# A change to a kernel

A Trainium2 kernel in raw Bass. Each change is traced through the code before it is run; then its result is given, and at the end why.

## The inputs

From the reference program:

~~~python
kernel_name = 'mk_metaformer_d4_conv_nchw512_r4_8f98a1'
~~~

The reference program's inputs, by name, type and shape:

~~~text
x: float32 [2, 128, 48, 48]
L0_conv_gn_w: float32 [128]
L0_conv_gn_b: float32 [128]
L0_conv_qkv_w: float32 [384, 128, 3, 3]
L0_conv_qkv_b: float32 [384]
L0_conv_scale: float32 [8]
L0_conv_out_w: float32 [128, 128, 3, 3]
L0_conv_out_b: float32 [128]
L0_ffn_gate_w: float32 [128, 8]
L0_ffn_w1: float32 [8, 128, 512]
L0_ffn_b1: float32 [8, 512]
L0_ffn_w2: float32 [8, 512, 128]
L0_ffn_b2: float32 [8, 128]
L0_ffn_ln_g: float32 [128]
L0_ffn_ln_b: float32 [128]
L1_conv_Wq: float32 [16, 128]
L1_conv_bq: float32 [16]
L1_conv_Wk: float32 [16, 128]
L1_conv_bk: float32 [16]
L1_conv_Wv: float32 [128, 128]
L1_conv_bv: float32 [128]
L1_ffn_Wr: float32 [128, 8]
L1_ffn_br: float32 [8]
L1_ffn_W1: float32 [8, 128, 512]
L1_ffn_b1: float32 [8, 512]
L1_ffn_W2: float32 [8, 512, 128]
L1_ffn_b2: float32 [8, 128]
L2_conv_conv_w: float32 [32, 128, 1, 1]
L2_conv_conv_b: float32 [32]
L2_conv_conv_k_w: float32 [1, 2, 1, 1]
L2_conv_conv_k_b: float32 [1]
L2_conv_conv_k2_w: float32 [1, 2, 1, 1]
L2_conv_conv_k2_b: float32 [1]
L2_conv_conv_kernel_w: float32 [25, 1, 1, 1]
L2_conv_conv_kernel_b: float32 [25]
L2_conv_conv_kernel2_w: float32 [9, 1, 1, 1]
L2_conv_conv_kernel2_b: float32 [9]
L2_conv_adap_bias: float32 [32]
L2_conv_atrous_bias: float32 [32]
L2_conv_fuse_w: float32 [128, 64, 1, 1]
L2_conv_fuse_b: float32 [128]
L2_ffn_weight: float32 [128, 128]
L2_ffn_bias: float32 [128]
L3_conv_dw_w: float32 [128, 1, 3, 3]
L3_conv_dw_b: float32 [128]
L3_conv_bn1_g: float32 [128]
L3_conv_bn1_b: float32 [128]
L3_conv_bn1_m: float32 [128]
L3_conv_bn1_v: float32 [128]
L3_conv_pw_w: float32 [128, 128, 1, 1]
L3_conv_pw_b: float32 [128]
L3_conv_bn2_g: float32 [128]
L3_conv_bn2_b: float32 [128]
L3_conv_bn2_m: float32 [128]
L3_conv_bn2_v: float32 [128]
L3_ffn_router_w: float32 [128, 8]
L3_ffn_w1: float32 [8, 128, 256]
L3_ffn_w2: float32 [8, 256, 128]
L3_ffn_w3: float32 [8, 128, 256]
~~~

## The kernel

This version passes the check below. Parts that the changes do not touch are left out, as marked.

~~~python
import math
import concourse.bass as bass
from concourse import mybir
from concourse.alu_op_type import AluOpType as ALU
from contextlib import ExitStack
F32 = mybir.dt.float32
F32R = mybir.dt.float32r
BF16 = mybir.dt.bfloat16
I32 = mybir.dt.int32
ACT = mybir.ActivationFunctionType
AX = mybir.AxisListType
ds = bass.ds
B, C, H, W = 2, 128, 48, 48
ROWS = B * H
TR = 8
T = TR * W
NT = ROWS // TR
TB = H // TR
NTOK = ROWS * W
NC = NTOK // 128
CH = T // 128
PW = W + 2
PF = W + 4
NH, DH = 8, 16
E = 8
QY, QX = 3, 8
WY, WX = QY + 6, QX + 6
KEYS = WY * WX
# ... lines 29 to 36 left out
PARTS = {1: 2, 2: 3}
JUDGED = C + E
TILES = {top: (top * (NTOK // PARTS[top]) + E * 127) // 128 for top in (1, 2)}
SLOTS = {top: -(-TILES[top] // GROUP) * GROUP for top in (1, 2)}
# ... lines 41 to 43 left out
    def __init__(self, engine, semaphore):
        self.engine, self.semaphore, self.count = engine, semaphore, 0
# ... lines 46 to 50 left out
    def __init__(self, columns):
        self.at, n = {}, 0
        for name, width in columns:
            self.at[name] = (n, width)
            n += width
        self.width = n
# ... lines 57 to 60 left out
    ("earlier", 128), ("tile_number", SLOTS[2]), ("order", E), ("lower", E * E),
# ... lines 62 to 74 left out
    def __init__(self, nc, name):
        self.nc, self.name, self.sems, self.ctx = nc, name, [], ExitStack()
    def sb(self, name, shape, dt=F32):
        return self.ctx.enter_context(self.nc.sbuf_tensor(f"{self.name}_{name}", shape, dt))
# ... lines 79 to 99 left out
def layer_norm(nc, P, name, X, eps, out, loads=()):
    HELD = 4
# ... lines 102 to 105 left out
        scale, shift = s.sb("scale", [128, NC]), s.sb("shift", [128, NC])
        normed = [s.sb(f"normed{u}", [128, CH, C]) for u in range(HELD)]
        turned = [s.ps(f"turned{u}") for u in range(2)]
# ... lines 109 to 221 left out
                pool.tensor_scalar(tables_rounded[1][0:1, :, :], P("scale", rows=1).rearrange("p (h a) -> p h a", a=1)
                                   .broadcast_to([1, NH, NQ]), -1.0, None, ALU.mult)
# ... lines 224 to 267 left out
def attention_layer(nc, P, high, low, wqkv_high, wqkv_low, wout, masks, query_side, V, Q, K, X, release, follow):
# ... lines 269 to 271 left out
    HELD = 3
    QS = 3
    with Stage(nc, "l0") as s:
        strip = [s.sb(f"strip{k}", [128, QY, W]) for k in range(2)]
        with ExitStack() as early:
            def of_early(n, shape, dt=F32):
                return early.enter_context(nc.sbuf_tensor(f"l0_{n}", shape, dt, side="right"))
            with ExitStack() as released:
                squares = [released.enter_context(nc.sbuf_tensor(f"l0_squares{m}", [128, TR, W], F32, side="right")) for m in range(2)]
                factor = [released.enter_context(nc.sbuf_tensor(f"l0_factor{m}", [128, TR, W], F32, side="right")) for m in range(2)]
            queries = [of_early(f"queries{k}", [128, NH, 2, QY * W], F32R) for k in reversed(range(QS))][::-1]
            parts = [of_early(f"parts{k}", [128, 2, QY * W], F32R) for k in range(2)]
# ... lines 284 to 298 left out
        conv_ready, conv_used, skipped, step = map(s.sem, ("conv_ready", "conv_used", "skipped", "step"))
        squared, summed, inv_ready, factor_ready, scaled = (
            [s.sem(f"{n}{m}") for m in range(2)] for n in ("squared", "summed", "inv_ready", "factor_ready", "scaled"))
        prepared, weights_rounded, weights_split = map(s.sem, ("prepared", "weights_rounded", "weights_split"))
        zeroed = [s.sem(f"zeroed{k}") for k in range(QS)]
        queries_loaded = [s.sem(f"queries_loaded{k}") for k in range(QS)]
        parts_rounded, parts_split, keys_rounded, keys_split, values_staged = map(
            s.sem, ("parts_rounded", "parts_split", "keys_rounded", "keys_split", "values_staged"))
# ... lines 307 to 318 stand in the diff
        HALF = 14
        def rows_of(t):
# ... lines 321 to 326 left out
        def windows(image, n):
            at = n % UPS * 2
            first, second = (min(max(bx * QX - 3, 0), W - WX) for bx in (at, at + 1))
# ... lines 330 to 341 left out
        with nc.Block() as block:
            @block.sync
            def _(sp):
                for k in range(STRIPS):
# ... lines 346 to 350 left out
                    for h in range(NH):
                        part = slice(h * DH, (h + 1) * DH)
# ... lines 353 to 402 left out
            def _(pe):
# ... lines 404 to 464 left out
                def convolve_out(t):
                    b, i = t // TB, t % TB
                    pe.wait_ge(strip_split, b * SPI + min(i * TR + TR, H - 1) // QY + 1)
                    if t >= 2:
                        pe.wait_ge(out_used, t - 1)
                    for k, (tap, w, x) in enumerate(out_of):
# ... lines 471 to 476 stand in the diff
                        if t > 0:
                            pe.wait_ge(conv_used, (t - 1) * 3 + c + 1)
# ... lines 479 to 489 left out
                        turn(n - 2)
                pe.wait_ge(exped, UNITS)
# ... lines 492 to 498 stand in the diff
            def _(act):
                act.preload_act_table(ACT.Sqrt)
                def evacuate(t, c):
                    act.wait_ge(conv_ready, t * 3 + c + 1)
                    act.activation(images[c][:, rows_of(t), :], rows48(conv[c][:, 0:T]), ACT.Identity, bias=P("qkv_b", first=c, width=1)).then_inc(conv_used, 1)
                def root(m, t):
                    act.wait_ge(inv_ready[m], t + 1)
                    act.activation(squares[m][:, :, :], factor[m][:, :, :], ACT.Sqrt, scale=P("channel_scale")).then_inc(factor_ready[m], 1)
                def round_queries(k):
# ... lines 508 to 510 left out
                    act.activation(parts[k % 2][:, 0, :], strip_of(Q, k), ACT.Copy).then_inc(parts_rounded, 1)
                def round_strip(k):
                    act.wait_ge(o_stored, (k + 1) * UPS)
                    act.activation(padded_rows(high, k), strip[k % 2][:, :, :], ACT.Copy).then_inc(strip_rounded, 1)
# ... lines 515 to 545 left out
            def _(dve):
# ... lines 547 to 554 left out
                def scale(m, t):
# ... lines 556 to 596 left out
                for n in range(UNITS + 2):
# ... lines 598 to 600 left out
                        normalise(n - 1)
                    if n >= 2:
# ... lines 603 to 609 stand in the diff
class Programs:
    def __init__(self, *programs):
        self.due = []
        for number, program in enumerate(programs):
            self.advance(number, program)
    def advance(self, number, program):
        time = next(program, None)
        if time is not None:
            self.due.append((time, number, program))
    def run(self, until=math.inf):
        while self.due:
            entry = min(self.due, key=lambda entry: entry[0:2])
            if entry[0] >= until:
                return
            self.due.remove(entry)
            self.advance(*entry[1:])
    def alongside(self, program, until):
        for time in program:
            self.run(min(time, until))
        self.run(until)
class Engines:
    def __init__(self, **programs):
# ... lines 632 to 643 stand in the diff
    parts = PARTS[top]
    NP = NC // parts
    TP = NP // CH
    tiles = TILES[top]
    groups = SLOTS[top] // G
    HID = 256 if gated_unit else 512
    HC = HID // 128
    OWN = w_in.shape[1] // E
    SENT = 1.3 * NP * top
# ... lines 653 to 666 stand in the diff
    def begun(move):
        half = PACED // 2
        between = min((parts - 1) * tiles - 3, (first_move + parts * tiles - 5) // 2)
        if move < half:
# ... lines 671 to 677 left out
    both = range(parts)
    outputs = 2 if second else 1
    XIN, RING, HELD = 3, 4, 3
    tokens = [room[:, :, :].rearrange("p r w -> p (r w)")[:, b * NP * C:(b + 1) * NP * C].rearrange("p (n c) -> p n c", c=C) for b in both]
    rows, others, stats, total, apart, squared, var, shifted, inv_var, rstd, scale, shift = ({} for _ in range(12))
    logits, below_peak, left, near, place, pick, peak, best, behind, summed, weight, counted = ({} for _ in range(12))
    tiles_of, starts, ends, lower, slot, slot_at, past, passed, code, codes = ({} for _ in range(10))
    x_in, xg, own, gated, h, y, turned, x_turned, pre, out = ([] for _ in range(10))
    def allocate(b, sb):
# ... lines 687 to 705 left out
    def banks(for_turned, for_out):
        turned[:], out[:] = for_turned, for_out
    rows_turned, rows_copied, x_turned_ready, xg_ready, own_ready, pre_ready, gate_ready, h_ready, out_ready, y_ready, back_turned, added = map(
        s.sem, ("rows_turned", "rows_copied", "x_turned_ready", "xg_ready", "own_ready", "pre_ready", "gate_ready", "h_ready",
                "out_ready", "y_ready", "back_turned", "added"))
    measured, root_in, root_out, scale_ready, tokens_ready, kept_ready, picked, ranked, slots_ready, codes_ready, exp_in, exp_out, landed, mixing, step = (
# ... lines 712 to 718 stand in the diff
    def per_token(ap):
        return along(ap, E)
    def every(ap, n):
        return ap.rearrange("p (a e) -> p a e", a=1).broadcast_to([ap.shape[0], n, ap.shape[1]])
    def apart_placed(b):
        return b < led and turned_banks == 2
    def placed(b):
        return (out[1] if apart_placed(b) else turned[0])[:, 0:(NP + 1) * E]
    def of_group(tensor, i):
        return tensor[i * G * 128:(i + 1) * G * 128, :].rearrange("(a p) c -> p a c", p=128)
    def until(g):
        return g // groups * tiles + min((g % groups + 1) * G, tiles)
    def expert_of(engine, b):
# ... lines 732 to 737 left out
        def expert(m):
            first = next(iter(held))
            return (held[first] >> (3 * (m - first * G))) & (E - 1)
        return load, expert
# ... lines 742 to 748 stand in the diff
                if b > 0 and t == 0 and not apart_placed(b):
                    pe.wait_ge(slots_ready[b - 1], top)
                if n >= turned_banks:
                    pe.wait_ge(rows_copied, n - turned_banks + 1)
# ... lines 753 to 759 stand in the diff
                pe.wait_ge(slots_ready[b - 1], top)
            pe.matmul(placed(b), earlier[:, :], counted[b][:, :, :].rearrange("p n e -> p (n e)"), start=True, stop=False)
            for n in range(NP):
                last = pe.matmul(placed(b)[:, (n + 1) * E:].rearrange("p (n e) -> p n e", e=E), ones[:, :], every(counted[b][:, n, :], NP - n),
# ... lines 764 to 766 left out
            for r in range(-2, tiles + 2):
                yield expert_at[b] + r * COST
                n = b * tiles + r
                if 0 <= r + 2 < tiles:
# ... lines 771 to 773 left out
                    if n >= 0:
                        pe.wait_ge(xg_ready, n + 1)
                    pe.transpose(x_turned[n % 2][:, 0:128], x_in[g % XIN][:, a, :], P("identity")).then_inc(x_turned_ready, 1)
                if 0 <= r < tiles:
                    if n == 0 and led:
                        pe.wait_ge(slots_ready[led - 1], top)
                    pe.wait_ge(xg_ready, n + 1)
                    pe.wait_ge(own_ready, n + 1)
                    if n >= 2:
                        pe.wait_ge(h_ready, n - 2 + 1)
                    for c in range(4):
                        last = pe.matmul(pre[n % 2][:, c * 128:(c + 1) * 128], own[n % RING][:, c * 128:(c + 1) * 128], xg[n % RING][:, :],
                                         start=True, stop=True)
                    last.then_inc(pre_ready, 1)
                if 0 <= r - 2 < tiles:
# ... lines 789 to 798 left out
                    last.then_inc(out_ready, 1)
            for i in range(TP):
                yield fetched_at(b, i + 1) + (4 if b == parts - 1 else 8)
                n = b * TP + i
                if i == 0:
                    pe.wait_ge(slots_ready[parts - 1], top)
                if n >= 2:
                    pe.wait_ge(added, n - 1)
# ... lines 807 to 809 left out
                    pe.wait_ge(fetched[b][i], 16 * CH)
# ... lines 811 to 829 stand in the diff
                act.wait_ge(rows_turned, n + 1)
                act.activation(rows[b][:, t * CH:(t + 1) * CH, :].rearrange("p n c -> p (n c)"), turned[n % 2][:, 0:CH * JUDGED], ACT.Copy).then_inc(rows_copied, 1)
            yield judged_at[b] + 2.0
# ... lines 833 to 835 left out
            for j in range(NP):
# ... lines 837 to 839 left out
                last = act.activation(tokens[b][:, j, :], rows[b][:, j, 0:C], ACT.Identity, bias=shift[b][outputs - 1][:, j:j + 1],
                                      scale=scale[b][outputs - 1][:, j:j + 1])
                if j % CH == CH - 1:
                    last.then_inc(tokens_ready[b], 1)
            if second:
                yield judged_at[b] + 10.0
                act.wait_ge(tokens_ready[b], TP)
                for j in range(NP):
                    last = act.activation(rows[b][:, j, 0:C], rows[b][:, j, 0:C], ACT.Identity, bias=shift[b][0][:, j:j + 1],
                                          scale=scale[b][0][:, j:j + 1])
# ... lines 850 to 859 left out
            for r in range(-2, tiles + 3):
                yield expert_at[b] + r * COST + 0.1
                n = b * tiles + r
                if 0 <= r + 2 < tiles:
# ... lines 864 to 870 stand in the diff
                        if n >= HELD:
                            act.wait_ge(h_ready, n - HELD + 1)
                        act.activation(gated[n % HELD][:, :], pre[n % 2][:, 0:HID], act_func).then_inc(gate_ready, 1)
                    else:
                        if n >= HELD:
                            act.wait_ge(out_ready, n - HELD + 1)
                        for c in range(HC):
                            last = act.activation(h[n % HELD][:, c * 128:(c + 1) * 128], pre[n % 2][:, c * 128:(c + 1) * 128], act_func,
                                                  bias=own[n % RING][:, HID + c:HID + c + 1])
                        last.then_inc(h_ready, 1)
                if gated_unit and 0 <= r - 3 < tiles:
                    u, a = b * groups + (r - 3) // G, (r - 3) % G
                    act.wait_ge(out_ready, n - 3 + 1)
# ... lines 884 to 900 stand in the diff
                for n in range(t * CH, (t + 1) * CH):
                    last = dve.bn_stats(stats[b][:, n, :], rows[b][:, n, 0:C])
            last.then_inc(measured[b], 1)
            yield judged_at[b] + 1.0
# ... lines 905 to 944 left out
            else:
                dve.tensor_tensor(counted[b][:, 0:NP, :], pick[b][0][:, :, :], pick[b][1][:, :, :], ALU.add).then_inc(picked[b], 1)
# ... lines 947 to 953 stand in the diff
            link(dve.tensor_scalar(tiles_of[b][:, :], tiles_of[b][:, :], ROUND, None, ALU.subtract))
            link(dve.tensor_tensor(lower[b][:, :, :], every(tiles_of[b][:, :], E), P("lower").rearrange("p (a e) -> p a e", e=E), ALU.mult))
            link(dve.tensor_reduce(starts[b][:, :], lower[b][:, :, :], AX.X, ALU.add))
            link(dve.tensor_tensor(place[b][:, :, :], placed(b)[:, 0:NP * E].rearrange("p (n e) -> p n e", e=E), every(starts[b][:, :], NP), ALU.add))
            for k in range(top):
                link(dve.tensor_tensor(near[b][:, :, :], place[b][:, :, :], pick[b][k][:, :, :], ALU.mult))
# ... lines 960 to 966 stand in the diff
            link(dve.tensor_scalar(passed[b][:, :], passed[b][:, :], float(E - 1), None, ALU.min))
# ... lines 968 to 985 left out
            for r in range(-2, tiles + 2):
                yield expert_at[b] + r * COST + 0.2
                n = b * tiles + r
                if r == -2:
# ... lines 990 to 998 stand in the diff
                        dve.wait_ge(pre_ready, n + 2 - RING + 1)
                        if not gated_unit:
                            dve.wait_ge(h_ready, n + 2 - RING + 1)
                    dve.tensor_copy(own[(n + 2) % RING][:, :], w_in[:, ds(expert(r + 2) * OWN, OWN)]).then_inc(own_ready, 1)
                if gated_unit:
                    if 0 <= r < tiles:
                        dve.wait_ge(gate_ready, n + 1)
                        if n >= HELD:
                            dve.wait_ge(out_ready, n - HELD + 1)
                        dve.tensor_tensor(h[n % HELD][:, :], gated[n % HELD][:, :], pre[n % 2][:, HID:2 * HID], ALU.mult).then_inc(h_ready, 1)
                elif 0 <= r - 2 < tiles:
                    u, a = b * groups + (r - 2) // G, (r - 2) % G
                    dve.wait_ge(out_ready, n - 2 + 1)
# ... lines 1012 to 1014 left out
            for i in range(TP + 1):
# ... lines 1016 to 1030 left out
                    last.then_inc(mixing[b], 1)
                if i >= 1:
# ... lines 1033 to 1044 stand in the diff
                pool.wait_ge(tokens_ready[b], n // CH + 1)
            if n == 0 and k == 0:
                pool.wait_ge(slots_ready[b], top)
            pool.indirect_dma_start(slots[b], bass.IndirectOffsetOnAxis(ap=slot_at[b][k][:, n:n + 1], axis=0), tokens[b][:, n, :],
# ... lines 1049 to 1102 left out
    engines = Engines(tensor=tensor_program(nc.tensor), scalar=scalar_program(nc.scalar), vector=vector_program(nc.vector),
                      gpsimd=gpsimd_program(nc.gpsimd), sync=sync_program(nc.sync))
    def finish():
        with s:
            for b in range(led, parts):
                allocate(b, lambda n, shape, dt=F32: s.ctx.enter_context(nc.sbuf_tensor(n, shape, dt)))
# ... lines 1109 to 1115 left out
            turned[:], out[:], x_turned[:], pre[:] = ([s.ps(f"{n}{u}") for u in range(2)] for n in ("turned", "out", "x_turned", "pre"))
            with nc.Block() as block:
# ... lines 1118 to 1127 left out
                def _(pool):
                    engines.gpsimd.run()
# ... lines 1130 to 1136 stand in the diff
    GROUPS = KEYS // T
    GS = B * GROUPS
    PIECES = 5
    PC = 512
    VC = C + 2
    STK = 112
    LOW_K, LOW_Q = 64, 96
    SCORES = 2
# ... lines 1145 to 1153 stand in the diff
            with nc.Block() as block:
                @block.tensor
# ... lines 1156 to 1186 left out
        staged = [s.sb(f"staged{u}", [STK, T], F32R) for u in range(2)]
        peaks = s.sb("peaks", [128, CH, PIECES])
# ... lines 1189 to 1194 left out
        sampled = [s.ps(f"sampled{u}") for u in range(2)]
        scores = [s.ps(f"scores{u}") for u in range(SCORES)]
        mixed = [s.ps(f"mixed{c}") for c in range(CH)]
        turned = s.ps("turned")
        q_staged, sampled_ready, sampled_used, peaks_ready, peaks_turned, peaks_staged, scored, exped, mixed_ready, normed_ready, mix_turned, added, step = map(
# ... lines 1200 to 1207 stand in the diff
            yield from body(0, 0, 0, 0)
            with engine.Fori(0, GROUPS // 2 - 1) as i:
                for u in range(2):
                    yield from body(i * 2 + (1 + u), 1 - u, 0, 0)
# ... lines 1212 to 1225 stand in the diff
                pool.tensor_copy(staged[0][:, :], q[:, 0:T]).then_inc(q_staged, 1)
                def stage(g, u, b, after):
                    yield planned(g, -0.5)
                    if after is not None:
                        pool.wait_ge(scored, g * KC + SCORES)
                        pool.tensor_copy(staged[1 - u][:, :], q[:, ds((g + 1) * T, T)]).then_inc(q_staged, 1)
# ... lines 1232 to 1245 stand in the diff
                    pe.wait_ge(added, g + 1)
                    for c in range(CH):
                        last = pe.matmul(turned[0:32, c * 128:(c + 1) * 128], peak_parts[:, c, :], P("identity"), start=True, stop=True)
                    last.then_inc(peaks_turned, 1)
                def weigh(g, b, n):
                    pe.wait_ge(exped, g * KC + n + 1 + SCORES)
# ... lines 1252 to 1262 left out
                def body(g, u, b, after):
                    pe.wait_ge(peaks_staged, g + 1)
                    for n in range(KC):
                        yield planned(g, n)
                        pe.wait_ge(exped, g * KC + n + 1)
                        pe.matmul(scores[n % SCORES][:, 0:T], k[:, (b * KC + n) * 128:(b * KC + n + 1) * 128], staged[u][:, :],
                                  start=True, stop=True).then_inc(scored, 1)
# ... lines 1270 to 1280 stand in the diff
                pe.sem_inc(mixed_ready, RING)
                for piece in range(CH * PIECES):
                    sample(0, 0, 0, piece % PIECES, piece // PIECES)
# ... lines 1284 to 1287 left out
            def _(act):
                act.preload_act_table(ACT.Exp)
                act.sem_inc(exped, SCORES)
                def body(g, u, b, after):
                    for n in range(KC):
                        yield planned(g, n)
                        act.wait_ge(scored, g * KC + n + 1 + SCORES)
                        act.wait_ge(mixed_ready, g * KC + n + 1)
                        act.activation(probs[n % RING][:, :], scores[n % SCORES][:, 0:T], ACT.Exp).then_inc(exped, 1)
                following.engines.scalar.alongside(groups(act, body), END)
# ... lines 1298 to 1309 stand in the diff
                    dve.tensor_reduce(minus_peak[:, :], peaks[:, :, :], AX.X, ALU.max, negate=True).then_inc(peak_step, 1)
                    dve.wait_ge(peak_step, g * 2 + 1)
# ... lines 1312 to 1316 left out
                    dve.tensor_copy(staged[u][0:32, :], turned[0:32, 0:T]).then_inc(peaks_staged, 1)
                def normalise(g):
                    dve.wait_ge(mixed_ready, (g + 1) * KC + RING)
# ... lines 1320 to 1327 left out
                def add(g):
                    dve.wait_ge(mix_turned, g + 1 + 1)
                    dve.scalar_tensor_tensor(tile(X, g), rows48(turned[:, 0:T]), P("bv"), tile(X, g), ALU.add, ALU.add).then_inc(added, 1)
                def body(g, u, b, after):
                    before = not (isinstance(g, int) and g == 0)
                    yield planned(g, 0)
# ... lines 1334 to 1344 stand in the diff
                dve.sem_inc(peaks_turned, 1)
                dve.sem_inc(mix_turned, 1)
                dve.sem_inc(normed_ready, 1)
                dve.sem_inc(added, 2)
# ... lines 1349 to 1356 left out
def dynamic_conv(nc, P, XN, X):
    TAPS = 10
    CM = 32
    with Stage(nc, "dc") as s:
# ... lines 1361 to 1365 left out
        bias = s.sb("bias", [128, 1])
# ... lines 1367 to 1377 left out
        def copy_of_f(t, j):
            b, i = t // TB, t % TB
            row = b * PF + i * TR + 2
            first = 1 if j == 3 else 0
            return F[j * CM:(j + 1) * CM, row:row + TR, first + 2 - j:2 - j + W], first
        with nc.Block() as block:
            @block.gpsimd
            def _(pool):
                pool.memset(F[:, :, :], 0.0).then_inc(zeroed, 1)
                for b in range(B):
                    pool.wait_ge(f_rounded, b + 1)
                    image = slice(b * PF, (b + 1) * PF)
# ... lines 1390 to 1416 left out
            def _(act):
                act.preload_act_table(ACT.Relu)
                act.wait_ge(zeroed, 1)
                for t in range(NT):
                    act.wait_ge(pre_ready, t + 1)
                    for j in range(2):
                        target, first = copy_of_f(t, j)
# ... lines 1424 to 1562 left out
        image = lambda tensor, b: tensor[:, b * H:(b + 1) * H, :]
# ... lines 1564 to 1641 left out
def build(nc, x, params, masks, query_side, wqkv_in, wout_in, w1_0, w2_0, b2_0, w1_1, w2_1, b2_1, w13_3, w2_3, out):
    IN, OUT, BESIDE = E * (512 + 4), E * 512, E * C
    slots, results = ([nc.dram_tensor(f"{n}{b}", (SLOTS[2] * 128, C), F32, kind="Internal").ap() for b in range(max(PARTS.values()))] for n in ("slots", "results"))
    with ExitStack() as ctx:
        sb = lambda name, shape, dt=F32: ctx.enter_context(nc.sbuf_tensor(name, shape, dt))
        X = sb("X", [128, ROWS, W])
        U = sb("U", [128, ROWS, W])
        params_sb = sb("params_sb", [128, PARAMS.width])
        judge = {layer: sb(f"judge_{layer}", [128, JUDGED]) for layer in (0, 1, 3)}
        router_bias = sb("router_bias", [128, E])
        zeros = sb("zeros", [128, C])
        earlier, ones = (sb(n, [128, 128], BF16) for n in ("earlier", "ones"))
        loaded, conv_loaded, masks_loaded, loaded_0, loaded_1, loaded_3, slots_cleared = map(
            nc.alloc_semaphore, ("loaded", "conv_loaded", "masks_loaded", "loaded_0", "loaded_1", "loaded_3", "slots_cleared"))
        def P(name, rows=128, first=0, width=None):
            at, w = PARAMS[name]
            return params_sb[0:rows, at + first:at + first + (width or w - first)]
        def images(tensor):
            return tensor[:, :, :].rearrange("p (b r) w -> p b (r w)", b=B)
        with Stage(nc, "given") as s:
            parts = s.sb("parts", [128, 4, E])
# ... lines 1663 to 1684 left out
                    dve.tensor_copy(earlier[:, :], P("earlier"))
                    dve.tensor_copy(ones[:, :], P("ones"))
# ... lines 1687 to 1691 left out
        cleared = (slots_cleared, 16 * max(PARTS.values()))
        with ExitStack() as layer:
            lsb = lambda name, shape, dt=F32, side="left": layer.enter_context(nc.sbuf_tensor(name, shape, dt, side=side))
# ... lines 1695 to 1698 left out
            high, low, wqkv_high, wqkv_low = (lsb(name, shape, F32R) for name, shape in (
                ("high", [128, B * PW, PW]), ("low", [128, B * PW, PW]), ("wqkv_high", [128, 9, 3 * C]), ("wqkv_low", [128, 9, 3 * C])))
            with ExitStack() as given:
                wqkv, masks_in, side_in, full = (given.enter_context(nc.sbuf_tensor(name, shape, F32, side="right")) for name, shape in (
                    ("wqkv", [128, 27 * C]), ("masks_in", [1 + QY + QX, 9, KEYS]), ("side_in", [1 + QY + QX, NH, NQ]), ("full", [128, ROWS, W])))
                layer_norm(nc, P, "ln0", X, 1e-6, U, loads=[(wqkv[:, :], wqkv_in, conv_loaded), (flat(wout), wout_in, conv_loaded),
                                                            (masks_in[:, :, :], masks, masks_loaded), (side_in[:, :, :], query_side, masks_loaded)])
                group_norm(nc, P, U, high, low, full, wqkv[:, :], flat(wqkv_high), flat(wqkv_low), conv_loaded,
                           (masks_in, side_in), (masks_sb, query_side_sb), masks_loaded,
                           [(slots[b].rearrange("(a p) c -> p a c", p=128), zeros[:, :].rearrange("p (a c) -> p a c", a=1).broadcast_to([128, SLOTS[2], C]))
                            for b in range(max(PARTS.values()))], slots_cleared)
            convolved = layer.enter_context(ExitStack())
# ... lines 1711 to 1722 stand in the diff
            attention_layer(nc, P, high, low, wqkv_high, wqkv_low, wout, masks_sb, query_side_sb, U, Q, K, X, convolved.close, experts_1)
        with ExitStack() as until_3:
            in_b, out_b, beside_b = (until_3.enter_context(nc.sbuf_tensor(n, [128, width], F32)) for n, width in (
                ("in_b", IN), ("out_b", OUT), ("beside_b", BESIDE)))
# ... lines 1727 to 1738 stand in the diff
                return third
            attention(nc, P, U, X, experts_3)
            third.finish()
        layer_norm(nc, P, "ln4", X, 1e-6, U)
        dynamic_conv(nc, P, U, X)
        layer_norm(nc, P, "ln5", X, 1e-5, U)
# ... lines 1745 to 1751 stand in the diff
            with nc.Block() as block:
# ... lines 1753 to 1821 left out
        for part in "gbmv":
            values[f"bn{n}_{part}"] = column(g[f"L3_conv_bn{n}_{part}"])
    packed = np.zeros((128, PARAMS.width), f)
    for name, (at, width) in PARAMS.at.items():
# ... lines 1826 to 1831 left out
        for v, first in enumerate((0, block, length - block)):
# ... lines 1833 to 1882 left out
~~~

## The check

Each version is built for the chip and then run in the instruction-level simulator with its race detector on. The run must end, and the outputs must be finite and agree with the reference within bounds. A version can fail by a data race, a semaphore race, a deadlock, NaN or inf, wrong values, a read of memory that it has not written, or a refusal by the build. The simulator fills memory that was never written with NaN and refuses most reads of bytes that still belong to an earlier tile.

## Change 1, to the kernel above

~~~diff
--- before.py
+++ after.py
@@ -307,12 +307,19 @@
         scored, exped, v_turned, v_ready, mixed_ready, sums_inverted, own_ready, normed_ready, o_turned, o_stored, strip_rounded, strip_split = map(
             s.sem, ("scored", "exped", "v_turned", "v_ready", "mixed_ready", "sums_inverted", "own_ready", "normed_ready",
                     "o_turned", "o_stored", "strip_rounded", "strip_split"))
-        out_ready, out_used = map(s.sem, ("out_ready", "out_used"))
+        out_ready, out_used, out_step = map(s.sem, ("out_ready", "out_used", "out_step"))
         images = (Q, K, V)
-        END = 70.0
+        END = 12 * 6.2 + 2.0
         def x_ready(engine, n):
             engine.wait_ge(out_used, n + 1)
-        following, loads = follow(Lead(2, 11.6, 5.8, 2, END, 0, 1.3, fold_at=27.0), x_ready)
+        OC, STEPS = 6.2, 3
+        def judge_at(b, t):
+            n = b * NT // 3 + t
+            return OC * (n + 2) - 0.1 if n < NT * 2 // 3 - 1 else OC * (n + 2) + 0.2
+        def send_paced(engine, move):
+            if move < STEPS * (NT - 7):
+                engine.wait_ge(out_step, STEPS * 7 + move)
+        following, loads = follow(Lead(judge_at, 2, (OC * 7 - 0.2, OC * 11 - 0.2), 2, END, 0, OC * 7 + 1.0, OC / STEPS), x_ready, send_paced)
         following.banks(mixed, turned_o)
         taps = lambda w_high, w_low: [(tap, w, x) for tap in range(9) for w, x in ((w_high, high), (w_high, low), (w_low, high))]
         into, out_of = taps(wqkv_high, wqkv_low), taps(wout_high, wout_low)
@@ -471,6 +478,8 @@
                         row = b * PW + i * TR + tap // 3
                         last = pe.matmul(rows48(scores[t % 2][:, 0:T]), w[:, tap, :], x[:, row:row + TR, tap % 3:tap % 3 + W],
                                          start=k == 0, stop=k == len(out_of) - 1)
+                        if k % (len(out_of) // STEPS) == 0:
+                            last.then_inc(out_step, 1)
                     last.then_inc(out_ready, 1)
                 for t in range(NT):
                     for c in range(3):
@@ -492,7 +501,7 @@
                 pe.wait_ge(weights_split, 9)
                 def convolutions():
                     for t in range(NT):
-                        yield 5.8 * t
+                        yield OC * t
                         convolve_out(t)
                 following.engines.tensor.alongside(convolutions(), END)
             @block.scalar
@@ -603,7 +612,7 @@
                         gather(n - 2)
                 def additions():
                     for t in range(NT):
-                        yield 5.8 * t + 5.8
+                        yield OC * t + OC - 0.2
                         dve.wait_ge(out_ready, t + 1)
                         dve.scalar_tensor_tensor(X[:, rows_of(t), :], rows48(scores[t % 2][:, 0:T]), P("out_b"), X[:, rows_of(t), :], ALU.add, ALU.add).then_inc(out_used, 1)
                 following.engines.vector.alongside(additions(), END)
@@ -632,12 +641,13 @@
         self.tensor, self.scalar, self.vector, self.gpsimd, self.sync = (
             programs[n] for n in ("tensor", "scalar", "vector", "gpsimd", "sync"))
 class Lead:
-    def __init__(self, parts, norm_at, gap, banks, end, sends_from, send_gap, fold_at=None):
-        self.parts, self.norm_at, self.gap, self.banks, self.end = parts, norm_at, gap, banks, end
-        self.sends_from, self.send_gap, self.fold_at = sends_from, send_gap, fold_at
+    def __init__(self, judge_at, parts, rank_at, banks, end, sends_from, send_at, send_gap):
+        self.judge_at, self.parts, self.rank_at, self.banks, self.end = judge_at, parts, rank_at, banks, end
+        self.sends_from, self.send_at, self.send_gap = sends_from, send_at, send_gap
 class Mixture:
-    def __init__(self, allocate, banks, engines, finish):
+    def __init__(self, allocate, banks, engines, finish, rows_copied, slots_ready):
         self.allocate, self.banks, self.engines, self.finish = allocate, banks, engines, finish
+        self.rows_copied, self.slots_ready = rows_copied, slots_ready
 def mixture(nc, P, name, X, room, eps, judge, bias, top, renormalise, w_in, w_out, b2, act_func, weights_loaded, loads, slots, slots_cleared, results,
             earlier, ones, second=None, gated_unit=False, lead=None, x_ready=None, send_paced=None):
     G = GROUP
@@ -653,14 +663,15 @@
     COST = 1.45 if gated_unit else 1.95
     led = lead.parts if lead else 0
     turned_banks = lead.banks if lead else 2
-    norm_at = [lead.norm_at + TP * lead.gap * b for b in range(led)] + [(lead.end + 1.0 if lead else 0.0) + 26.0 * b for b in range(parts - led)]
-    gap = [lead.gap] * led + [1.0] * (parts - led) if lead else [1.0] * parts
-    judged_at = [norm_at[b] + TP * gap[b] for b in range(parts)]
-    sent_at = judged_at[0] + 11.0
+    from_end = lead.end + 1.0 if lead else 0.0
+    def judge_at(b, t):
+        return lead.judge_at(b, t) if b < led else from_end + 26.0 * (b - led) + t
+    judged_at = [judge_at(b, TP - 1) + 1.0 for b in range(parts)]
+    rank_at = [lead.rank_at[b] if b < led else judged_at[b] + 8.0 for b in range(parts)]
+    sent_at = lead.send_at if lead else judged_at[0] + 11.0
     send_gap = lead.send_gap if lead else 1.3
     expert_at = [(lead.end + 5.0 if lead else 26.0 + SENT) + tiles * COST * b for b in range(parts)]
     weights_at = [judged_at[b] + (8.5 if lead else 16.0) for b in range(parts)]
-    fold_at = lead.fold_at if lead else expert_at[0] - 12
     MOVES = NP * top
     PACED = 2 * (parts - 1) * MOVES
     first_move = lead.sends_from if lead else 0
@@ -712,7 +723,6 @@
         [s.sem(f"{n}{b}") for b in both] for n in (
             "measured", "root_in", "root_out", "scale_ready", "tokens_ready", "kept_ready", "picked", "ranked", "slots_ready",
             "codes_ready", "exp_in", "exp_out", "landed", "mixing", "step"))
-    folded, biased, w_scaled, table_loaded = map(s.sem, ("folded", "biased", "w_scaled", "table_loaded"))
     x_loaded = [s.sem(f"x_loaded{u}") for u in range(XIN)]
     stored = [s.sem(f"stored{u}") for u in range(2)]
     fetched = [[s.sem(f"fetched{b}{i}") for i in range(TP)] for b in both]
@@ -742,7 +752,7 @@
     def tensor_program(pe):
         def part(b):
             for t in range(TP):
-                yield norm_at[b] + t * gap[b]
+                yield judge_at(b, t)
                 n = b * TP + t
                 if b < led:
                     x_ready(pe, n)
@@ -753,7 +763,7 @@
                 for j in range(CH):
                     last = pe.matmul(turned[n % 2][:, j * JUDGED:(j + 1) * JUDGED], chunk(X, n * CH + j), judge[:, :], start=True, stop=True)
                 last.then_inc(rows_turned, 1)
-            yield judged_at[b] + 8.0
+            yield rank_at[b]
             pe.wait_ge(rows_copied, (b + 1) * TP)
             pe.wait_ge(picked[b], 1)
             if b > 0 and apart_placed(b):
@@ -811,19 +821,11 @@
                 for j in range(CH):
                     last = pe.transpose(turned[n % 2][:, j * C:(j + 1) * C], tokens[b][:, i * CH + j, :], P("identity"))
                 last.then_inc(back_turned, 1)
-        def fold():
-            yield fold_at
-            pe.wait_ge(*weights_loaded)
-            for e in range(E):
-                for c in range(4):
-                    last = pe.matmul(out[0][:, e * 4 + c:e * 4 + c + 1], w_in[:, e * OWN + c * 128:e * OWN + (c + 1) * 128], P("ln_b"),
-                                     start=True, stop=True)
-            last.then_inc(folded, 1)
-        return Programs(*[part(b) for b in both], *([fold()] if second else []))
+        return Programs(*[part(b) for b in both])
     def scalar_program(act):
         def part(b):
             for t in range(TP):
-                yield norm_at[b] + t * gap[b] + 0.5
+                yield judge_at(b, t) + 0.5
                 if b == 0 and t == 0 and not lead:
                     act.preload_act_table(ACT.Sqrt)
                 n = b * TP + t
@@ -864,7 +866,10 @@
                     act.wait_ge(x_turned_ready, n + 2 + 1)
                     if n + 2 >= RING:
                         act.wait_ge(pre_ready, n + 2 - RING + 1)
-                    act.activation(xg[(n + 2) % RING][:, :], x_turned[n % 2][:, 0:128], ACT.Copy).then_inc(xg_ready, 1)
+                    if second:
+                        act.activation(xg[(n + 2) % RING][:, :], x_turned[n % 2][:, 0:128], ACT.Identity, bias=P("ln_b"), scale=P("ln_g")).then_inc(xg_ready, 1)
+                    else:
+                        act.activation(xg[(n + 2) % RING][:, :], x_turned[n % 2][:, 0:128], ACT.Copy).then_inc(xg_ready, 1)
                 if 0 <= r < tiles:
                     act.wait_ge(pre_ready, n + 1)
                     if gated_unit:
@@ -884,17 +889,12 @@
                     if u >= 2:
                         act.wait_ge(stored[u % 2], u // 2 * 16)
                     act.activation(y[u % 2][:, a, :], out[(n - 3) % 2][:, 0:C], ACT.Copy).then_inc(y_ready, 1)
-        def fold():
-            yield fold_at + 3
-            act.wait_ge(folded, 1)
-            for e in range(E):
-                act.activation(w_in[:, e * OWN:e * OWN + HID], w_in[:, e * OWN:e * OWN + HID], ACT.Copy, scale=P("ln_g")).then_inc(w_scaled, 1)
-        return Programs(*[part(b) for b in both], *([fold()] if second else []))
+        return Programs(*[part(b) for b in both])
     def vector_program(dve):
         def part(b):
             link = Chain(dve, step[b])
             for t in range(TP):
-                yield norm_at[b] + t * gap[b] + 1
+                yield judge_at(b, t) + 1.0
                 dve.wait_ge(rows_copied, b * TP + t + 1)
                 if t == 0:
                     dve.memset(counted[b][:, NP, :], 0.0)
@@ -947,7 +947,7 @@
                 if not renormalise:
                     dve.tensor_tensor(below_peak[b][:, :, :], logits[b][:, :, :], per_token(peak[b][0][:, :]), ALU.subtract)
                 dve.tensor_tensor(behind[b][:, :], peak[b][1][:, :], peak[b][0][:, :], ALU.subtract).then_inc(exp_in[b], 1)
-            yield judged_at[b] + 10.0
+            yield rank_at[b] + 1.0
             dve.wait_ge(ranked[b], 1)
             link(dve.tensor_scalar(tiles_of[b][:, :], placed(b)[:, NP * E:(NP + 1) * E], 127.0, 1.0 / 128, ALU.add, ALU.mult))
             link(dve.tensor_scalar(tiles_of[b][:, :], tiles_of[b][:, :], 63.75 / 128, ROUND, ALU.subtract, ALU.add))
@@ -960,7 +960,7 @@
                 link(dve.tensor_reduce(slot[b][k][:, :], near[b][:, :, :], AX.X, ALU.add))
                 last = dve.tensor_copy(slot_at[b][k][:, :], slot[b][k][:, :])
                 last.then_inc(slots_ready[b], 1)
-            yield judged_at[b] + 15.0
+            yield rank_at[b] + 6.0
             link(dve.scalar_tensor_tensor(ends[b][:, :], starts[b][:, :], 1.0 / 128, tiles_of[b][:, :], ALU.mult, ALU.add))
             link(dve.tensor_tensor(past[b][:, :, :], every(ends[b][0:1, :], groups * G), along(P("tile_number", rows=1, width=groups * G), E), ALU.is_le))
             link(dve.tensor_reduce(passed[b][:, :], past[b][:, :, :], AX.X, ALU.add))
@@ -990,9 +990,6 @@
                     dve.wait_ge(codes_ready[b], 1)
                     if b == 0:
                         dve.wait_ge(*weights_loaded)
-                        if second:
-                            dve.wait_ge(w_scaled, E)
-                            dve.wait_ge(biased, 1)
                 load(max(r - 2, 0))
                 if 0 <= r + 2 < tiles:
                     if n + 2 >= RING:
@@ -1033,12 +1030,7 @@
                     n = b * TP + i - 1
                     dve.wait_ge(back_turned, n + 1)
                     dve.tensor_tensor(tile(X, n), tile(X, n), rows48(turned[n % 2][:, 0:T]), ALU.add).then_inc(added, 1)
-        def fold():
-            yield fold_at + 7
-            dve.wait_ge(folded, 1)
-            b1 = w_in.rearrange("p (e k) -> p e k", e=E)[:, :, HID:OWN]
-            dve.tensor_tensor(b1, b1, out[0][:, 0:E * 4].rearrange("p (e k) -> p e k", e=E), ALU.add).then_inc(biased, 1)
-        return Programs(*[part(b) for b in both], *([fold()] if second else []))
+        return Programs(*[part(b) for b in both])
     def gpsimd_program(pool):
         def send(b, n, k):
             if k == 0 and n % CH == 0:
@@ -1130,7 +1122,7 @@
                 @block.sync
                 def _(sp):
                     engines.sync.run()
-    return Mixture(allocate, banks, engines, finish)
+    return Mixture(allocate, banks, engines, finish, rows_copied, slots_ready)
 def attention(nc, P, XN, X, follow):
     KEYS = H * W
     KC = KEYS // 128
@@ -1145,9 +1137,9 @@
     RING = 6
     with Stage(nc, "at") as s:
         q, k = (s.sb(n, [STK, NTOK], F32R) for n in ("q", "k"))
-        high = [s.sb(f"high{m}", [128, T], F32R) for m in range(2)]
         v = s.sb("v", [128, NC, VC])
         with ExitStack() as first:
+            high = [first.enter_context(nc.sbuf_tensor(f"at_high{m}", [128, T], F32R)) for m in range(2)]
             proj = [first.enter_context(nc.psum_tensor(f"at_proj{m}", [128, 512], F32)) for m in range(2)]
             values = [first.enter_context(nc.psum_tensor(f"at_values{u}", [128, 512], F32)) for u in range(2)]
             projected, copied, proj_used, valued, values_used = map(s.sem, ("projected", "copied", "proj_used", "valued", "values_used"))
@@ -1200,8 +1192,9 @@
             s.sem, ("q_staged", "sampled_ready", "sampled_used", "peaks_ready", "peaks_turned", "peaks_staged", "scored", "exped",
                     "mixed_ready", "normed_ready", "mix_turned", "added", "step"))
         peak_step, inv_ready = s.sem("peak_step"), s.sem("inv_ready")
-        PERIOD, STEP = 25.0, 1.33
+        PERIOD, STEP = 22.5, 1.25
         END = PERIOD * GS
+        TP, SENDS = GROUPS, 9 * KC + 12
         def planned(g, n):
             return PERIOD * g + STEP * n if isinstance(g, int) else 0.0
         def groups(engine, body):
@@ -1212,14 +1205,24 @@
             yield from body(GROUPS - 1, 1, 0, 1)
             for g in range(GROUPS, GS):
                 yield from body(g, g % 2, 1, 1 if g + 1 < GS else None)
-        def bank_of(u, piece, alone):
-            return sampled[1 if alone else (u + piece) % 2]
+        def judge_at(b, t):
+            g = GROUPS + b * 4 + t // 2
+            return planned(g, 9 + t % 2 * 3) - 0.1 if g < GS else END + 1.0 + t % 2
         def x_ready(engine, n):
-            engine.wait_ge(added, n + 1 + 2)
+            g = GROUPS + n // TP * 4 + n % TP // 2
+            if g < GS:
+                engine.wait_ge(added, g - 1 + 1 + 2)
+        def bank_taken(engine, g):
+            if GROUPS <= g < GROUPS + 3:
+                engine.wait_ge(following.rows_copied, 2 * (g - GROUPS) + 2)
+            elif g == GROUPS + 3:
+                engine.wait_ge(following.slots_ready[0], 1)
+            elif g > GROUPS + 3:
+                engine.wait_ge(following.rows_copied, TP + 2 * (g - GROUPS - 4) + 2)
         def send_paced(engine, move):
-            engine.wait_ge(scored, (GROUPS + 2) * KC + 2 * move - 2)
-        following = follow(Lead(1, PERIOD * GROUPS + 12, 4.0, 1, END, 10, 2 * STEP), x_ready, send_paced)
-        following.banks([sampled[0], sampled[0]], [])
+            engine.wait_ge(scored, SENDS + 2 * move - 4)
+        following = follow(Lead(judge_at, 2, (planned(9, 9) - 0.1, END + 9.0), 1, END, 4, planned(9, 12), 2 * STEP), x_ready, send_paced)
+        following.banks([turned, turned], [])
         with nc.Block() as block:
             @block.gpsimd
             def _(pool):
@@ -1232,14 +1235,14 @@
                 following.engines.gpsimd.alongside(groups(pool, stage), END)
             @block.tensor
             def _(pe):
-                def sample(g, u, image, j, c, alone=False):
+                def sample(g, u, image, j, c):
                     piece = c * PIECES + j
                     number = g * (CH * PIECES) + piece
                     if piece == 0:
                         pe.wait_ge(q_staged, g + 1)
-                    pe.wait_ge(sampled_used, number + (2 if alone else 1))
+                    pe.wait_ge(sampled_used, number + 1)
                     cols = min(PC, KEYS - j * PC)
-                    pe.matmul(bank_of(u, piece, alone)[:, 0:cols], staged[u][:, c * 128:(c + 1) * 128],
+                    pe.matmul(sampled[(u + piece) % 2][:, 0:cols], staged[u][:, c * 128:(c + 1) * 128],
                               k[:, image * KEYS + j * PC:image * KEYS + j * PC + cols], start=True, stop=True).then_inc(sampled_ready, 1)
                 def turn_peaks(g):
                     pe.wait_ge(peaks_ready, g + 1)
@@ -1270,11 +1273,13 @@
                         if n >= 2:
                             weigh(g, b, n - 2)
                         if after is not None and n < CH * PIECES:
-                            sample(g + 1, 1 - u, after, n % PIECES, n // PIECES, alone=b == 1)
+                            sample(g + 1, 1 - u, after, n % PIECES, n // PIECES)
                         if n == 5 and not (isinstance(g, int) and g == 0):
                             turn_mix(g - 1)
                     weigh(g, b, KC - 2)
                     weigh(g, b, KC - 1)
+                    if b == 1:
+                        bank_taken(pe, g)
                     if after is not None:
                         turn_peaks(g + 1)
                 pe.sem_inc(scored, SCORES)
@@ -1298,12 +1303,12 @@
             @block.vector
             def _(dve):
                 link = Chain(dve, step)
-                def take_peaks(g, u, pieces, alone=False):
+                def take_peaks(g, u, pieces):
                     for piece in pieces:
                         yield planned(g, piece - KC)
                         c, j = piece // PIECES, piece % PIECES
                         dve.wait_ge(sampled_ready, g * (CH * PIECES) + piece + 1)
-                        dve.tensor_reduce(peaks[:, c, j:j + 1], bank_of(u, piece, alone)[:, 0:min(PC, KEYS - j * PC)], AX.X, ALU.max).then_inc(sampled_used, 1)
+                        dve.tensor_reduce(peaks[:, c, j:j + 1], sampled[(u + piece) % 2][:, 0:min(PC, KEYS - j * PC)], AX.X, ALU.max).then_inc(sampled_used, 1)
                 def stage_peaks(g, u):
                     dve.wait_ge(sampled_used, (g + 1) * (CH * PIECES) + FREE)
                     dve.wait_ge(peaks_turned, g + 1)
@@ -1334,11 +1339,11 @@
                     if before:
                         normalise(g - 1)
                     if after is not None:
-                        yield from take_peaks(g + 1, 1 - u, range(6), alone=b == 1)
+                        yield from take_peaks(g + 1, 1 - u, range(6))
                     if before:
                         add(g - 1)
                     if after is not None:
-                        yield from take_peaks(g + 1, 1 - u, range(6, CH * PIECES), alone=b == 1)
+                        yield from take_peaks(g + 1, 1 - u, range(6, CH * PIECES))
                         yield planned(g, KC - 3)
                         stage_peaks(g + 1, 1 - u)
                 dve.sem_inc(sampled_used, FREE)
@@ -1711,12 +1716,12 @@
             Q, K = (convolved.enter_context(nc.sbuf_tensor(n, [128, ROWS, W], F32, side="right")) for n in ("Q", "K"))
             in_a = out_a = beside_a = first = None
             weights_a, first_lead, loads_b = ctx.enter_context(ExitStack()), ctx.enter_context(ExitStack()), []
-            def experts_1(lead, x_ready):
+            def experts_1(lead, x_ready, send_paced):
                 nonlocal in_a, out_a, beside_a, first
                 in_a, out_a, beside_a = (weights_a.enter_context(nc.sbuf_tensor(n, [128, width], F32, side="right")) for n, width in (
                     ("in_a", IN), ("out_a", OUT), ("beside_a", BESIDE)))
                 first = mixture(nc, P, "m1", X, U, 1e-5, judge[0], router_bias[:, :], 2, False, in_a[:, :], out_a, beside_a, ACT.Gelu, (loaded_0, 48),
-                                loads_b, slots, cleared, results, earlier, ones, second=1e-5, lead=lead, x_ready=x_ready)
+                                loads_b, slots, cleared, results, earlier, ones, second=1e-5, lead=lead, x_ready=x_ready, send_paced=send_paced)
                 for b in range(lead.parts):
                     first.allocate(b, lambda n, shape, dt=F32: first_lead.enter_context(nc.sbuf_tensor(n, shape, dt, side="right")))
                 return first, [(in_a[:, :], w1_0, loaded_0), (out_a[:, :], w2_0, loaded_0), (beside_a[:, :], b2_0, loaded_0)]
@@ -1727,12 +1732,14 @@
             loads_b.extend([(in_b[:, :], w1_1, loaded_1), (out_b[:, :], w2_1, loaded_1), (beside_b[:, :], b2_1, loaded_1)])
             first.finish()
             first_lead.close()
+            weights_a.close()
+            in_3, out_3 = (ctx.enter_context(nc.sbuf_tensor(n, [128, width], F32, side="right")) for n, width in (("in_3", OUT), ("out_3", OUT // 2)))
             layer_norm(nc, P, "ln2", X, 1e-6, U)
             third = None
             def experts_3(lead, x_ready, send_paced):
                 nonlocal third
                 third = mixture(nc, P, "m3", X, U, 1e-5, judge[1], P("br"), 1, False, in_b[:, :], out_b, beside_b, ACT.Gelu, (loaded_1, 48),
-                                [(in_a[:, 0:OUT], w13_3, loaded_3), (out_a[:, 0:OUT // 2], w2_3, loaded_3)],
+                                [(in_3[:, :], w13_3, loaded_3), (out_3[:, :], w2_3, loaded_3)],
                                 slots, cleared, results, earlier, ones, lead=lead, x_ready=x_ready, send_paced=send_paced)
                 for b in range(lead.parts):
                     third.allocate(b, lambda n, shape, dt=F32: until_3.enter_context(nc.sbuf_tensor(n, shape, dt, side="right")))
@@ -1745,7 +1752,7 @@
         quantised(nc, P, U, X)
         layer_norm(nc, P, "ln6", X, 1e-6, U)
         pruned(nc, P, U, X)
-        mixture(nc, P, "m7", X, U, 1e-5, judge[3], None, 2, True, in_a[:, 0:OUT], out_a, None, ACT.Silu, (loaded_3, 32), [],
+        mixture(nc, P, "m7", X, U, 1e-5, judge[3], None, 2, True, in_3[:, :], out_3, None, ACT.Silu, (loaded_3, 32), [],
                 slots, cleared, results, earlier, ones, gated_unit=True).finish()
         with Stage(nc, "store") as s:
             stored = s.sem("stored")
~~~

### Trace

1. Hunks in order.
- l0 setup: new semaphore `out_step`, `END` = 76.4, new `judge_at`, `send_paced`, new `Lead` arguments.
- `convolve_out`: `out_step` incremented on some taps.
- PE and DVE convolution times use `OC`.
- `Lead`: new arguments; `Mixture`: new fields `rows_copied`, `slots_ready`.
- `mixture` timing: `judge_at`, `rank_at`, `sent_at`.
- Fold semaphores, the three `fold` programs and two DVE waits removed; yields retimed.
- `xg` copy applies `ln_g`, `ln_b` when `second`.
- `attention`: `high` moved into `first`; new timing; `x_ready` changed; `bank_taken` added; two led parts; banks `[turned, turned]`; `sampled` alternates always.
- `build`: `send_paced` passed to m1; `weights_a` closed; `in_3`, `out_3` allocated and used by m3 loads and m7.

2. Constants: NT = 12, TB = 6, NC = 36, CH = 3, KC = 18, GROUPS = 6, GS = 12. m1 (top 2): parts 3, NP 12, TP 4. m3 (top 1): parts 2, NP 18, TP 6, matching `TP = GROUPS`.

3. `out_step`: `out_of` has 27 entries, so k = 0, 9, 18 increment; k = 26 carries only `out_ready`. Total 36. `send_paced` waits for 21 + move, move < 15, at most 35: reachable. The Trainium skill, TensorE: Matmul & The Clock Gate, states that matmuls complete in program order, so the count is unambiguous.

4. l0 `judge_at`: `b * NT // 3 + t` = 4b + t. n = 0: PE at 12.3 waits `out_used` ≥ 1; DVE adds tile 0 at 6.0 after the convolution at 0. n = 7: PE at 56.0 needs 8; addition at 49.4. Rank b = 0 at 43.2: judged_at[0] = 31.9; copy of n = 3 at 31.4; `picked` precedes it if its unprinted yields are below +11. Does `placed(0)` = `out[1]` clash with judging at 43.3? Judging writes `turned[n % 2]`, another bank. Rank b = 1 at 68.0 waits `slots_ready[0]`, posted at 44.2. No cycle among printed lines.

5. Removed folds. The fold computed w·ln_b into the bias and scaled w by ln_g per input channel. `x_turned` has channels on partitions, so `ln_g * x + ln_b` per partition gives the same pre-activation. Both operands are SBUF columns, the input PSUM, legal on ScalarE. `weights_loaded` is still waited on by DVE. `second` is set only for m1, and m1's `w_in` is now unmodified. Equivalent.

6. Bank `turned` in attention now has five writers: `turn_mix`, `turn_peaks`, m3 judging, m3 ranking (`placed` = `turned[0]`, banks = 1). PE order in group g ≥ 6, from `alongside`: yield at n = 5, then `turn_mix(g-1)`; judging at planned(g, 9) − 0.1 and planned(g, 12) − 0.1; `bank_taken`; `turn_peaks(g+1)`. Schedule: b = 0 at g = 6, 7, 8; rank at g = 9; b = 1 at g = 10, 11 and t = 4, 5 after END (270).

7. Judging against `add(g-1)`, the reader of `turn_mix`. `added` starts at 2, so `add(g-1)` brings it to g + 2. `x_ready` waits `g - 1 + 1 + 2` = g + 2. For n = 0: 8, covering add(0..5), so X tile 0 is ready too. n = 6 + t: g = 10 + t//2; n = 6 waits 12 (add(9)), X tile 6 covered. n = 8, 9: 13. n = 10, 11: g = 12, no wait; these run in `finish`, a later block. Successive judgings wait `rows_copied` ≥ n. DVE issues `add(g-1)` after six peak pieces, near planned(g, 5), ahead of m3 work at planned(g, 9) + 0.9: no cycle.

8. `bank_taken` before `turn_peaks(g+1)`: g = 6: 2; g = 7: 4; g = 8: 6; g = 9: `slots_ready[0]`; g = 10: 6 + 2 = 8; g = 11: 10. Judgings so far are 2, 4, 6, then 8 and 10; copies are issued on ACT 0.5 later. All match. `turn_peaks(g+1)` also waits `added` ≥ g + 2. `turn_mix(g)` against `stage_peaks` and, for g = 11, after the loop: its waits are left out; PE passed `peaks_staged` at the body start and `bank_taken(11)`.

9. Rank b = 0 at planned(9, 9) − 0.1 = 213.65. Its matmul writes `placed(0)` = `turned[:, 0:152]`. In group 9 `turn_mix(8)` wrote `turned` after the n = 5 yield (208.75), and DVE `add(8)` reads `turned[:, 0:T]`, bringing `added` to 11. Does the rank wait for it? Printed lines: `pe.wait_ge(rows_copied, (b + 1) * TP)`, `pe.wait_ge(picked[b], 1)`, and a `slots_ready` wait only for `b > 0 and apart_placed(b)`. `x_ready` is called in the judging loop alone, and no judging falls in group 9; the last `added` wait on PE by `x_ready` was 10.

10. Indirect order for step 9? `picked[0]`: judged_at[0] = planned(8, 12) + 0.9 = 195.9; group 8 ends its yields on DVE at 198.75, group 9 `add(8)` is issued after the yields up to 202.5 + 6.25 = 208.75. `picked` would follow `add(8)` on DVE only if its yield exceeded +12.85; those yields are left out, but the passing code ranked at +8 and DVE consumed `ranked` at +10, so `picked` lies before +10, i.e. 205.9. It precedes `add(8)`.

11. Second indirect path: `sample(10, piece)` at n = piece waits `sampled_used` ≥ number + 1. `FREE` is left out. With two banks alternating, `number + 1` waits for piece − 2 when FREE = 2 (removed `alone` form: number + 2, piece − 1, consistent). DVE order in group 9: pieces 0..5, `add(8)`, pieces 6..14. The rank is issued at the yield n = 9 (213.75 > 213.65), after sample of piece 8, which waits for the reduce of piece 6. That reduce is issued after `add(8)` on DVE. The Trainium skill, PSUM — Partial Sum Buffer, states the VectorE queue is strict FIFO and increments fire on completion; it states completion order only for matmuls. So the reduce starts after the add, and completion of the add's read is covered by that wait through queue order. Step 9's gap is closed by this: the −0.1 placement at n = 9 sits right behind that wait, though no semaphore of the add itself is in the chain.

12. Rank readers: DVE at 214.65 reads `placed(0)`, posts `slots_ready[0]`; `bank_taken(9)` waits, as does judging b = 1. Rank b = 1 at 279, in `finish`, with new banks; NP·E + E = 152 columns fit.

13. m3 sends: from 217.5, `scored` ≥ 170 + 2·move; total `scored` 218; yield planned(9, 12) has issued about 9·18 + 12 + 2 = 176, and move 4 needs 178, posted by PE independently of the pool until `q_staged` for the next group, staged at the group start. The lines calling `send_paced` are left out.

14. Space: `in_3` 16 KiB, `out_3` 8 KiB replace 36.5 KiB of `weights_a`, net −12.5 KiB; a second led part of m3 is added during attention; `high` shrinks by 3 KiB. The total cannot be formed. m7 reads `in_3`, `out_3` after `loaded_3` ≥ 32, two loads. `weights_a.close()` follows `first_lead.close()` in stack order; `Q`, `K` were already released.

15. Weighing: no certain fault appears. The riskiest new access is the rank matmul into `turned` in group 9, closed only by `pe.wait_ge(sampled_used, number + 1)` for piece 8 through DVE queue order. A data race there is the leading alternative, then space and unprinted pacing. The forecast is a pass, with modest confidence.

Verdict before the run: it passes the check (chance of passing: 52 in 100).

### Result

The version deadlocked.

~~~text
DeadlockException: Deadlock detected!
simulate(): machine quiescent with 17 timeline(s) still parked — deadlock:
  core 0 I-20568: parked on SemWait { wait: SyncWait { sync_type: semaphore, id: 199, ant_name: Some("m3_slots_ready1"), wait_mode: sem_ge_imm, wait_value: Some(1), wait_reg: None }, receive_overhead_ns: 12 }
  core 0 I-22917: parked on SemWait { wait: SyncWait { sync_type: semaphore, id: 175, ant_name: Some("m3_pre_ready"), wait_mode: sem_ge_imm, wait_value: Some(1), wait_reg: None }, receive_overhead_ns: 8 }
  core 0 I-23470: parked on SemWait { wait: SyncWait { sync_type: semaphore, id: 175, ant_name: Some("m3_pre_ready"), wait_mode: sem_ge_imm, wait_value: Some(1), wait_reg: None }, receive_overhead_ns: 11 }
[cut]
~~~

## Trying a fix

The first message line shows a wait for `m3_slots_ready1` to reach 1; two others wait for `m3_pre_ready` to reach 1, and the rest is cut. Only PE's `if n == 0 and led:` fits the first: `led` is now 2 for m3, so it names `slots_ready[1]`. That wait falls at `expert_at[0]` = END + 5 = 275, but part 1 ranks on the same PE at END + 9 = 279. DVE can post `slots_ready[1]` only after `ranked[1]`, so PE waits for its own later matmul, and `pre_ready` stays 0. The new second led part, ranked in `finish`, set this off. The wait must name the last part ranked before `lead.end`: part 0 for m3, part 1 for m1. An earlier rank would need part 1's last judgings and the rank itself issued on PE before 275.

~~~diff
--- before.py
+++ after.py
@@ -787,5 +787,5 @@
                 if 0 <= r < tiles:
                     if n == 0 and led:
-                        pe.wait_ge(slots_ready[led - 1], top)
+                        pe.wait_ge(slots_ready[max(k for k in range(led) if rank_at[k] < lead.end)], top)
                     pe.wait_ge(xg_ready, n + 1)
                     pe.wait_ge(own_ready, n + 1)
~~~

For m3 the wait becomes `slots_ready[0]`, already posted after the rank at 213.65; for m1 it stays `slots_ready[1]`. PE then posts `pre_ready` at 275 and reaches the rank at 279. The remaining risks are `picked[1]` lying behind an expert wait on DVE, since this rank stands only 6 after `judged_at[1]`, a race in group 9 on `turned`, and unprinted pacing of the sends. The interleaving matches the base's unled part, so a pass is more likely than not. Chance of passing: 73 in 100.

The patched version passed the check.

The run confirms that the wait on part 1's rank caused the deadlock; the patched version was not run on a chip. The patch cures it and gives up no part of the change: m3 now waits on `slots_ready[0]`, which `bank_taken` has already awaited on PE. The try's "Only PE's `if n == 0 and led:` fits the first" is false: `pool.wait_ge(slots_ready[b], top)` and `pe.wait_ge(slots_ready[parts - 1], top)` also fit. The unreached `pre_ready` rules out the second, which PE issues after the first expert matmuls. The Pool's wait is ruled out too: before its first send of part 1 the Pool waits for `pre_ready`, which stays 0. The passing run, in which only PE's wait differs, agrees.

## Why change 1 failed

The rule comes from the code: an engine cannot wait on a count that depends on its own later instructions. `Programs` issues by ascending planned time, so the expert wait at `lead.end + 5.0` precedes a rank planned at `END + 9.0` on the same engine.

In the passing kernel `led` was 1 for m3, and part 0 was ranked inside attention, so the same line named a count already posted.

A chip would hang too (not run); the Trainium skill, Debugging Trainium Hangs, names unsatisfiable semaphore waits as a cause.

The trace in hindsight. Step 1 noted "two led parts", but no step listed the uses of `led`. Step 12 came closest: "Rank b = 1 at 279, in `finish`, with new banks". It checked only the width of the bank, not whether something blocks PE before 279. The printed `expert_at` line was enough to order the two, so step 15's "no certain fault appears" is false.

Two counts are off. Step 6 says five writers and lists four. In step 14 `weights_a` holds 9248 × 4 = 36,992 bytes, about 36.1 KiB, so the net is about −12.1 KiB.

The accesses suspected in steps 9 to 11 stand unchanged in the patched version, and the simulator reported no race there: PE's wait on `sampled_used` for a reduce that DVE issues after the add covers the add's read.

To carry over. When a change alters a count such as `led` or moves a planned issue time, re-evaluate every untouched wait that the count indexes or whose increment is moved. Where the increment depends on instructions of the waiting engine itself, check that those are issued before the wait.
